# Second layer's prologue rescheduled: router logits before the dt projection, softplus split into phases, routing-weight transposes and second biases interleaved with the shared experts

A Trainium2 kernel in raw Bass, reviewed for correctness before it was run.

## The reference

~~~python
import numpy as np
import jax
import jax.numpy as jnp
def _softmax(x, axis=-1):
    return jax.nn.softmax(x, axis=axis)
def _gelu(x):
    return jax.nn.gelu(x, approximate=True)
def _silu(x):
    return jax.nn.silu(x)
def _sigmoid(x):
    return jax.nn.sigmoid(x)
def _layernorm(x, axis=-1, eps=1e-05):
    m = jnp.mean(x, axis=axis, keepdims=True)
    v = jnp.var(x, axis=axis, keepdims=True)
    return (x - m) / jnp.sqrt(v + eps)
def _scatter_add(tgt, idx, src, axis=0):
    return tgt.at[idx].add(src)
def _segment_sum(src, seg, n):
    return jax.ops.segment_sum(src, seg, n)
kernel_name = 'mk_prb_d2_jaxref_r8_6e8930'
def setup_inputs(seed: int=0):
    np.random.seed(seed)
    _w = jnp.asarray
    def _L0_attn_setup():
        import jax, jax.numpy as jnp
        import numpy as np
        from jax import lax
        B, S, D = (4, 512, 128)
        EPS = 1e-06
        def gate_loop_operator(k, v, q, a):
            def binary_operator(e_i, e_j):
                a_i, kv_i = e_i
                a_j, kv_j = e_j
                return (a_j * a_i, a_j * kv_i + kv_j)
            kv = (k * v).astype(jnp.complex64)
            _, y = lax.associative_scan(binary_operator, (a, kv), axis=1)
            return q * jnp.real(y)
        key = jax.random.key(seed)
        ks = jax.random.split(key, 8)
        std = 0.01
        return {'x': jax.random.normal(ks[0], (B, S, D), dtype=jnp.float32), 'wq': jax.random.normal(ks[1], (D, D), dtype=jnp.float32) * std, 'wk': jax.random.normal(ks[2], (D, D), dtype=jnp.float32) * std, 'wv': jax.random.normal(ks[3], (D, D), dtype=jnp.float32) * std, 'wa': jax.random.normal(ks[4], (D, 2 * D), dtype=jnp.float32) * std, 'wg': jax.random.normal(ks[5], (D, D), dtype=jnp.float32) * std, 'wo': jax.random.normal(ks[6], (D, D), dtype=jnp.float32) * std, 'rms_scale': jnp.ones((D,), dtype=jnp.float32)}
    _L0_attn_in = _L0_attn_setup()
    def _L0_ffn_setup():
        import jax, jax.numpy as jnp
        import numpy as np
        TOP_K = 2
        key = jax.random.key(seed)
        k1, k2, k3, k4 = jax.random.split(key, 4)
        B, S, H, F, E = (2, 256, 128, 352, 8)
        hidden_states = jax.random.normal(k1, (B, S, H), dtype=jnp.float32)
        wqkv = jax.random.normal(k2, (3 * E, H), dtype=jnp.float32) * 0.02
        w1 = jax.random.normal(k3, (E, 2 * F, H), dtype=jnp.float32) * 0.02
        w2 = jax.random.normal(k4, (E, H, F), dtype=jnp.float32) * 0.02
        return {'hidden_states': hidden_states, 'wqkv': wqkv, 'w1': w1, 'w2': w2}
    _L0_ffn_in = _L0_ffn_setup()
    def _L1_attn_setup():
        import jax, jax.numpy as jnp
        import numpy as np
        B, T, H, N = (4, 256, 128, 16)
        DT_MIN, DT_MAX = (0.001, 0.1)
        A_INIT_MIN, A_INIT_MAX = (0.5, 2.0)
        def _inv_softplus(x):
            return x + jnp.log(-jnp.expm1(-x))
        def _reference_tuple_inner(x, A_log, B_mat, C_mat, D_vec, W_dt, b_dt):
            u = x
            A = -jnp.exp(A_log)
            dt = jax.nn.softplus(jnp.einsum('bth,gh->btg', u, W_dt) + b_dt)
            state0 = jnp.zeros((u.shape[0], A_log.shape[0], A_log.shape[1]), dtype=u.dtype)
            def step(state, inp):
                dt_t, u_t = inp
                dtA = dt_t[..., None]
                A_bar = jnp.exp(dtA * A)
                state = A_bar * state + dtA * B_mat * u_t[..., None]
                y_t = jnp.einsum('bhn,hn->bh', state, C_mat) + D_vec * u_t
                return (state, y_t)
            state_final, ys = jax.lax.scan(step, state0, (dt.transpose(1, 0, 2), u.transpose(1, 0, 2)))
            out = ys.transpose(1, 0, 2)
            return (out, state_final)
        key = jax.random.key(seed)
        kx, ka, kb, kc, kw, kdt = jax.random.split(key, 6)
        x = jax.random.normal(kx, (B, T, H), dtype=jnp.float32)
        A_log = jax.random.uniform(ka, (H, N), minval=np.log(A_INIT_MIN), maxval=np.log(A_INIT_MAX), dtype=jnp.float32)
        B_mat = 0.02 * jax.random.normal(kb, (H, N), dtype=jnp.float32)
        C_mat = 0.02 * jax.random.normal(kc, (H, N), dtype=jnp.float32)
        D_vec = jnp.ones((H,), dtype=jnp.float32)
        W_dt = 0.02 * jax.random.normal(kw, (H, H), dtype=jnp.float32)
        b_dt = _inv_softplus(jax.random.uniform(kdt, (H,), minval=DT_MIN, maxval=DT_MAX, dtype=jnp.float32))
        return {'x': x, 'A_log': A_log, 'B_mat': B_mat, 'C_mat': C_mat, 'D_vec': D_vec, 'W_dt': W_dt, 'b_dt': b_dt}
    _L1_attn_in = _L1_attn_setup()
    def _L1_ffn_setup():
        import jax, jax.numpy as jnp
        import numpy as np
        B, S, D = (4, 64, 128)
        E, K, H = (64, 8, 32)
        ES, HS = (2, 256)
        key = jax.random.key(seed)
        ks = jax.random.split(key, 8)
        scale = 0.02
        rn = lambda k, shape, s: jax.random.normal(k, shape, jnp.float32) * s
        return {'x': rn(ks[0], (B, S, D), 1.0), 'router_w': rn(ks[1], (D, E), scale), 'router_b': jnp.zeros((E,), jnp.float32), 'w1': rn(ks[2], (E, D, H), scale), 'b1': jnp.zeros((E, H), jnp.float32), 'w2': rn(ks[3], (E, H, D), scale), 'b2': jnp.zeros((E, D), jnp.float32), 'sw1': rn(ks[4], (ES, D, HS), scale), 'sb1': jnp.zeros((ES, HS), jnp.float32), 'sw2': rn(ks[5], (ES, HS, D), scale), 'sb2': jnp.zeros((ES, D), jnp.float32)}
    _L1_ffn_in = _L1_ffn_setup()
    _d = {'L0_attn_x': _L0_attn_in['x'], 'L0_attn_wq': _L0_attn_in['wq'], 'L0_attn_wk': _L0_attn_in['wk'], 'L0_attn_wv': _L0_attn_in['wv'], 'L0_attn_wa': _L0_attn_in['wa'], 'L0_attn_wg': _L0_attn_in['wg'], 'L0_attn_wo': _L0_attn_in['wo'], 'L0_attn_rms_scale': _L0_attn_in['rms_scale'], 'L0_ffn_wqkv': _L0_ffn_in['wqkv'], 'L0_ffn_w1': _L0_ffn_in['w1'], 'L0_ffn_w2': _L0_ffn_in['w2'], 'L1_attn_A_log': _L1_attn_in['A_log'], 'L1_attn_B_mat': _L1_attn_in['B_mat'], 'L1_attn_C_mat': _L1_attn_in['C_mat'], 'L1_attn_D_vec': _L1_attn_in['D_vec'], 'L1_attn_W_dt': _L1_attn_in['W_dt'], 'L1_attn_b_dt': _L1_attn_in['b_dt'], 'L1_ffn_router_w': _L1_ffn_in['router_w'], 'L1_ffn_router_b': _L1_ffn_in['router_b'], 'L1_ffn_w1': _L1_ffn_in['w1'], 'L1_ffn_b1': _L1_ffn_in['b1'], 'L1_ffn_w2': _L1_ffn_in['w2'], 'L1_ffn_b2': _L1_ffn_in['b2'], 'L1_ffn_sw1': _L1_ffn_in['sw1'], 'L1_ffn_sb1': _L1_ffn_in['sb1'], 'L1_ffn_sw2': _L1_ffn_in['sw2'], 'L1_ffn_sb2': _L1_ffn_in['sb2']}
    _x0 = _d['L0_attn_x']
    _d['L0_attn_x'] = jax.random.normal(jax.random.fold_in(jax.random.key(seed), 1), (4, 512, 128), dtype=_x0.dtype)
    del _x0
    return _d
def reference(L0_attn_x, L0_attn_wq, L0_attn_wk, L0_attn_wv, L0_attn_wa, L0_attn_wg, L0_attn_wo, L0_attn_rms_scale, L0_ffn_wqkv, L0_ffn_w1, L0_ffn_w2, L1_attn_A_log, L1_attn_B_mat, L1_attn_C_mat, L1_attn_D_vec, L1_attn_W_dt, L1_attn_b_dt, L1_ffn_router_w, L1_ffn_router_b, L1_ffn_w1, L1_ffn_b1, L1_ffn_w2, L1_ffn_b2, L1_ffn_sw1, L1_ffn_sb1, L1_ffn_sw2, L1_ffn_sb2):
    def _L0_attn_ref(x, wq, wk, wv, wa, wg, wo, rms_scale):
        import jax, jax.numpy as jnp
        import numpy as np
        from jax import lax
        B, S, D = (4, 512, 128)
        EPS = 1e-06
        def gate_loop_operator(k, v, q, a):
            def binary_operator(e_i, e_j):
                a_i, kv_i = e_i
                a_j, kv_j = e_j
                return (a_j * a_i, a_j * kv_i + kv_j)
            kv = (k * v).astype(jnp.complex64)
            _, y = lax.associative_scan(binary_operator, (a, kv), axis=1)
            return q * jnp.real(y)
        xn = x * lax.rsqrt(jnp.mean(x * x, axis=-1, keepdims=True) + EPS) * rms_scale
        q = xn @ wq
        k = xn @ wk
        v = xn @ wv
        a = xn @ wa
        g = xn @ wg
        a_r, a_i = jnp.split(a, 2, axis=-1)
        a_c = lax.complex(a_r, a_i)
        magnitude = jax.nn.sigmoid(jnp.abs(a_c))
        phase = jnp.angle(a_c)
        a_c = magnitude * jnp.exp(1j * phase)
        y = gate_loop_operator(k, v, q, a_c)
        y = y * jax.nn.silu(g)
        return y @ wo
    def _L0_ffn_ref(hidden_states, wqkv, w1, w2):
        import jax, jax.numpy as jnp
        import numpy as np
        TOP_K = 2
        b, s, h = hidden_states.shape
        E = w1.shape[0]
        mixed = hidden_states @ wqkv.T
        q, k, v = jnp.split(mixed, 3, axis=-1)
        q = q.astype(jnp.float32)
        k = k.astype(jnp.float32)
        v = v.astype(jnp.float32)
        attn = jax.nn.softmax(q[..., :, None] * k[..., None, :], axis=-1)
        logits = jnp.einsum('bsej,bsj->bse', attn, v).reshape(-1, E)
        top_logits, idx = jax.lax.top_k(logits, TOP_K)
        scores = jax.nn.softmax(top_logits.astype(jnp.float32), axis=-1).astype(hidden_states.dtype)
        N = b * s
        x = hidden_states.reshape(N, h)
        token_ids = jnp.repeat(jnp.arange(N), TOP_K)
        expert_ids = idx.reshape(-1)
        x_rep = x[token_ids]
        out = jnp.zeros_like(x_rep)
        for e in range(E):
            h1 = x_rep @ w1[e].T
            a, g = jnp.split(h1, 2, axis=-1)
            he = jax.nn.silu(a) * g @ w2[e].T
            out = out + jnp.where((expert_ids == e)[:, None], he, jnp.zeros((), out.dtype))
        out = out * scores.reshape(-1, 1)
        combined = out.reshape(N, TOP_K, h).sum(axis=1)
        return combined.reshape(b, s, h)
    def _L1_attn_ref(x, A_log, B_mat, C_mat, D_vec, W_dt, b_dt):
        import jax, jax.numpy as jnp
        import numpy as np
        B, T, H, N = (4, 256, 128, 16)
        DT_MIN, DT_MAX = (0.001, 0.1)
        A_INIT_MIN, A_INIT_MAX = (0.5, 2.0)
        def _inv_softplus(x):
            return x + jnp.log(-jnp.expm1(-x))
        def _reference_tuple_inner(x, A_log, B_mat, C_mat, D_vec, W_dt, b_dt):
            u = x
            A = -jnp.exp(A_log)
            dt = jax.nn.softplus(jnp.einsum('bth,gh->btg', u, W_dt) + b_dt)
            state0 = jnp.zeros((u.shape[0], A_log.shape[0], A_log.shape[1]), dtype=u.dtype)
            def step(state, inp):
                dt_t, u_t = inp
                dtA = dt_t[..., None]
                A_bar = jnp.exp(dtA * A)
                state = A_bar * state + dtA * B_mat * u_t[..., None]
                y_t = jnp.einsum('bhn,hn->bh', state, C_mat) + D_vec * u_t
                return (state, y_t)
            state_final, ys = jax.lax.scan(step, state0, (dt.transpose(1, 0, 2), u.transpose(1, 0, 2)))
            out = ys.transpose(1, 0, 2)
            return (out, state_final)
        return _reference_tuple_inner(x, A_log, B_mat, C_mat, D_vec, W_dt, b_dt)[0]
    def _L1_ffn_ref(x, router_w, router_b, w1, b1, w2, b2, sw1, sb1, sw2, sb2):
        import jax, jax.numpy as jnp
        import numpy as np
        B, S, D = (4, 64, 128)
        E, K, H = (64, 8, 32)
        ES, HS = (2, 256)
        b_, s_, d_ = x.shape
        xf = x.reshape(-1, d_)
        probs = jax.nn.softmax(xf @ router_w + router_b, axis=-1)
        tw, ti = jax.lax.top_k(probs, K)
        tw = tw / jnp.sum(tw, axis=-1, keepdims=True)
        def body(acc, p):
            W1, B1, W2, B2, e = p
            h = jax.nn.silu(xf @ W1 + B1) @ W2 + B2
            cw = jnp.sum(jnp.where(ti == e, tw, 0.0), axis=-1)
            return (acc + cw[:, None] * h, None)
        routed, _ = jax.lax.scan(body, jnp.zeros_like(xf), (w1, b1, w2, b2, jnp.arange(w1.shape[0])))
        def shared_mlp(W1, B1, W2, B2):
            return jax.nn.silu(xf @ W1 + B1) @ W2 + B2
        shared = jnp.sum(jax.vmap(shared_mlp)(sw1, sb1, sw2, sb2), axis=0)
        return (routed + shared).reshape(b_, s_, d_)
    x = L0_attn_x
    xn = _layernorm(x, axis=-1)
    x = x + _L0_attn_ref(xn, L0_attn_wq, L0_attn_wk, L0_attn_wv, L0_attn_wa, L0_attn_wg, L0_attn_wo, L0_attn_rms_scale) + _L0_ffn_ref(xn, L0_ffn_wqkv, L0_ffn_w1, L0_ffn_w2)
    xn = _layernorm(x, axis=-1)
    x = x + _L1_attn_ref(xn, L1_attn_A_log, L1_attn_B_mat, L1_attn_C_mat, L1_attn_D_vec, L1_attn_W_dt, L1_attn_b_dt) + _L1_ffn_ref(xn, L1_ffn_router_w, L1_ffn_router_b, L1_ffn_w1, L1_ffn_b1, L1_ffn_w2, L1_ffn_b2, L1_ffn_sw1, L1_ffn_sb1, L1_ffn_sw2, L1_ffn_sb2)
    return x
_drawn_inputs = setup_inputs
def setup_inputs(seed=0):
    import zlib
    import numpy as np
    out = dict(_drawn_inputs(seed))
    spreads = {'L0_attn_rms_scale': (1.0, 0.6),
     'L1_attn_D_vec': (1.0, 0.2),
     'L1_ffn_router_b': (0.0, 0.586),
     'L1_ffn_b1': (0.0, 0.8),
     'L1_ffn_b2': (0.0, 0.442),
     'L1_ffn_sb1': (0.0, 1.916),
     'L1_ffn_sb2': (0.0, 0.334)}
    factors = {'L0_attn_wq': 8.0,
     'L0_attn_wk': 8.0,
     'L0_attn_wv': 8.0,
     'L0_attn_wa': 8.0,
     'L0_attn_wg': 8.0,
     'L0_attn_wo': 8.0,
     'L0_ffn_wqkv': 8.0,
     'L0_ffn_w1': 8.0,
     'L0_ffn_w2': 8.0,
     'L1_attn_A_log': 8.0,
     'L1_attn_B_mat': 64.0,
     'L1_attn_C_mat': 64.0,
     'L1_attn_W_dt': 64.0,
     'L1_attn_b_dt': 64.0,
     'L1_ffn_router_w': 3.553,
     'L1_ffn_w1': 8.0,
     'L1_ffn_w2': 8.0,
     'L1_ffn_sw1': 5.927}
    for name, (base, spread) in spreads.items():
        noise = np.random.default_rng([zlib.crc32(name.encode()), seed]).standard_normal(out[name].shape)
        drawn = base * np.exp(spread * noise) if base else spread * noise
        out[name] = jnp.asarray(drawn.astype(out[name].dtype))
    for name, factor in factors.items():
        out[name] = (out[name] * factor).astype(out[name].dtype)
    return out
~~~

## The kernel before

This version passed the check below.

Parts that the change does not touch are left out, as marked.

~~~python
import math
from contextlib import ExitStack
import concourse.bass as bass
from concourse import mybir
ALU = mybir.AluOpType
ACT = mybir.ActivationFunctionType
AX = mybir.AxisListType.X
F32 = mybir.dt.float32
F32R = mybir.dt.float32r
BF16 = mybir.dt.bfloat16
P = 128
TB = 512
ROUND_TURN = 1.5 * 2.0 ** 10
ROUND_INT = 1.5 * 2.0 ** 23
V_RMS, V_D, V_BDT, V_SB2, V_SB1, V_B1 = 0, 1, 2, 3, 5, 9
N_VEC = 25
class Chain:
    def __init__(self, eng, sem, at=0):
        self.eng, self.sem, self.base, self.n = eng, sem, at, 0
    def __call__(self, ins):
        ins.then_inc(self.sem, 1)
        self.n += 1
# ... lines 23 to 25 left out
def program(nc, x, wq, wk, wv, wa, wg, wo, rms_scale, wqkv, w1, w2, A_log, B_mat, C_mat, D_vec, W_dt, b_dt,
            router_w, router_b, rw1, rb1, rw2, rb2, sw1, sb1, sw2, sb2, out):
    NB, T, D = x.shape
    NTOK = NB * T
    NT = NTOK // P
    TPB = TB // P
    E0, F2, _ = w1.shape
    F = F2 // 2
    FT = [(s, min(P, F - s)) for s in range(0, F, P)]
    NF = len(FT)
    E1, _, H1 = rw1.shape
    GE = P // H1
    NG = E1 // GE
    NS = A_log.shape[1]
    ES, _, HS = sw1.shape
    NSH = ES * HS // P
    LN_EPS, RMS_EPS = 1e-5, 1e-6
# ... lines 43 to 47 left out
    with ExitStack() as ctx:
        def sb(name, shape, dt=F32):
            return ctx.enter_context(nc.sbuf_tensor(name, shape, dt))
        def sem(name):
            return ctx.enter_context(nc.semaphore(name))
# ... lines 53 to 105 left out
        at = {n: sb(f"at_{n}", [P, TB]) for n in (
            "k", "kv", "ar", "ai", "sq", "m2", "mag", "decay", "theta", "neg", "q", "s0", "s1")}
        u_t = xr_tok[:].rearrange("p a b -> p (a b)")
        y_t = xn_tok[:].rearrange("p a b -> p (a b)")
        dt_t = sb("dt_t", [P, NTOK])
        win_t = sb("win_t", [P, NTOK])
        cwt = sb("cwt", [P, TB])
        cw_b2 = sb("cw_b2", [E1, 2, TB])
        cw_hm = sb("cw_hm", [P, NTOK], BF16)
        cw_l = sb("cw_l", [P, NTOK], BF16)
# ... lines 116 to 120 left out
        psum = ctx.enter_context(nc.psum_tensor("psum", [P, 8, TB], F32))
        ps = [psum[:, n, :] for n in range(8)]
        x_in = [sem(f"x_in{b}") for b in range(NB)]
        turn_in, proj_in, late_in = sem("turn_in"), sem("proj_in"), sem("late_in")
        e_in = [sem(f"e_in{j}") for j in range(2)]
        g_in = [sem(f"g_in{j}") for j in range(2)]
        g_w2_in = [sem(f"g_w2_in{j}") for j in range(2)]
        dve_own, act_own, pool_own = sem("dve_own"), sem("act_own"), sem("pool_own")
        out_done = sem("out_done")
        consts_ready = sem("consts_ready")
        var_ready, root_ready = sem("var_ready"), sem("root_ready")
        tok_ready = sem("tok_ready")
        small_turned, small_copied = sem("small_turned"), sem("small_copied")
        weights_split = sem("weights_split")
        turned, hi_ready, lo_ready = sem("turned"), sem("hi_ready"), sem("lo_ready")
        qkv_made, qkv_copied = sem("qkv_made"), sem("qkv_copied")
        r0_arg, r0_exp = sem("r0_arg"), sem("r0_exp")
        e_turned, e_copied, e_split, w2_ready = sem("e_turned"), sem("e_copied"), sem("e_split"), sem("w2_ready")
        a_made, g_made, silu_done, gated = sem("a_made"), sem("g_made"), sem("silu_done"), sem("gated")
        o_made, o_added = sem("o_made"), sem("o_added")
        att_pe, att_act, att_dve = sem("att_pe"), sem("att_act"), sem("att_dve")
        u_ready = sem("u_ready")
        dt_made, sp_exp, sp_poly, win_ready = sem("dt_made"), sem("sp_exp"), sem("sp_poly"), sem("win_ready")
        logits_made, r1_arg, r1_exp = sem("logits_made"), sem("r1_arg"), sem("r1_exp")
        cw_ready, cw_turned, cw_copied, cw_split = sem("cw_ready"), sem("cw_turned"), sem("cw_copied"), sem("cw_split")
        sh_made, sh_silu, sh_used, b2_used = sem("sh_made"), sem("sh_silu"), sem("sh_used"), sem("b2_used")
        g_split, h_made, cwx_made = sem("g_split"), sem("h_made"), sem("cwx_made")
        tanh_done, c1_done, hid_done, g_out = sem("tanh_done"), sem("c1_done"), sem("hid_done"), sem("g_out")
        decay_ready, scanned, weighted, y_added = sem("decay_ready"), sem("scanned"), sem("weighted"), sem("y_added")
        y_done, sum_ready, sum_turned, x2_ready = (
            sem("y_done"), sem("sum_ready"), sem("sum_turned"), sem("x2_ready"))
        def product(pe, acc, w_hi, w_lo, m_hi, m_lo):
            pe.matmul(acc, w_hi, m_hi, start=True, stop=False)
            pe.matmul(acc, w_lo, m_hi, start=False, stop=False)
            return pe.matmul(acc, w_hi, m_lo, start=False, stop=True)
        def blk(buf, b):
            return buf[:, b * TB:(b + 1) * TB]
        act_passed, pool_passed = sem("act_passed"), sem("pool_passed")
        NBLK = NB
        EPI = 2
        STEPS = EPI * NBLK * NF
        OUTS = EPI * NBLK
        N_ATT_PE, N_ATT_ACT, N_ATT_DVE = 7, 15, 29
        GPI = 2
        GSTEPS = GPI * NBLK
        hid_ring = [hid[:, r, 0, :] for r in range(2)]
        c1_ring = [hid[:, r, 1, :] for r in range(2)]
        RING = 4
        decay_ring = [at[n] for n in ("k", "kv", "m2", "mag")]
        state_ring = [at[n] for n in ("ar", "ai", "decay", "theta")]
        term_ring = [at[n] for n in ("sq", "neg")]
        softplus_bufs = [[at[n] for n in names] for names in (
            ("s0", "s1", "q"), ("m2", "decay", "mag"), ("k", "kv", "ar"), ("ai", "neg", "sq"))]
        A = {n: a[:, :] for n, a in at.items()}
        block = ctx.enter_context(nc.Block())
        @block.sync
        def _(sp):
            def load_expert(e, j):
                for half in range(2):
                    r0 = half * F
                    sp.dma_start(e_raw1[j][:, half * NF:half * NF + 2, :],
                                 w1[e, r0:r0 + 2 * P, :].rearrange("... (c p) d -> ... p c d", p=P)
                                 ).then_inc(e_in[j], 16)
                    sp.dma_start(e_raw1[j][0:FT[2][1], half * NF + 2, :],
                                 w1[e, r0 + 2 * P:r0 + F, :]).then_inc(e_in[j], 16)
                sp.dma_start(e_raw2[j][:, :], w2[e, :, :]).then_inc(e_in[j], 16)
# ... lines 187 to 195 left out
            for b in range(NB):
                sp.dma_start(res[:, b * TPB:(b + 1) * TPB, :], x_v[:, b * TPB:(b + 1) * TPB, :]).then_inc(x_in[b], 16)
                if b == 0:
                    sp.dma_start(turn_raw[0:3 * E0, 0, :], wqkv).then_inc(turn_in, 16)
                    sp.dma_start(turn_raw[:, 1, :], W_dt).then_inc(turn_in, 16)
                    sp.dma_start(vec_raw[V_RMS:V_RMS + 1, :], row(rms_scale)).then_inc(turn_in, 16)
                    sp.dma_start(vec_raw[V_D:V_D + 1, :], row(D_vec)).then_inc(turn_in, 16)
                    sp.dma_start(vec_raw[V_BDT:V_BDT + 1, :], row(b_dt)).then_inc(turn_in, 16)
                    sp.dma_start(vec_raw[V_SB2:V_SB2 + ES, :], sb2).then_inc(turn_in, 16)
                    sp.dma_start(vec_raw[V_SB1:V_SB1 + NSH, :], sb1.rearrange("e (c h) -> (e c) h", h=P)
                                 ).then_inc(turn_in, 16)
                    sp.dma_start(vec_raw[V_B1:V_B1 + NG, :], rb1.rearrange("(g e) h -> g (e h)", e=GE)
# ... lines 208 to 214 left out
            load_expert(1, 1)
            sp.dma_start(rout_raw[:, :], router_w).then_inc(late_in, 16)
            sp.dma_start(rbias[:, :], row(router_b).to_broadcast([P, E1])).then_inc(late_in, 16)
            sp.dma_start(sw1_raw[:, :, :], sw1.rearrange("e d h -> d e h")).then_inc(late_in, 16)
            sp.dma_start(sw2_sb[:, :, :], sw2.rearrange("e (c h) d -> h (e c) d", h=P)).then_inc(late_in, 16)
            sp.dma_start(b2_sb[:, :], rb2).then_inc(late_in, 16)
            for n, w in enumerate((A_log, B_mat, C_mat)):
                sp.dma_start(ssm_raw[:, n, :], w).then_inc(late_in, 16)
            load_group(0, 0)
            load_group(1, 1)
# ... lines 225 to 241 left out
        def _(pool):
# ... lines 243 to 259 left out
            split(proj_raw[:, :, :], proj_hi[:, :, :], proj_lo[:, :, :])
            pool.nop().then_inc(weights_split, 1)
            own(pool.memset(sel[:, :], 0.0))
            sel_v = sel[:, :].rearrange("p (c h) -> p c h", h=H1)
# ... lines 264 to 273 left out
            for j in range(EPI):
                pool.wait_ge(e_copied, 2 * j + 2)
                expert_w1(j)
                expert_w2(j)
            pool.wait_ge(late_in, 16 * 8)
            split(rout_raw[:, :], rout_hi[:, :], rout_lo[:, :])
            split(sw1_raw[:, :, :], sw1_hi[:, :, :], sw1_lo[:, :, :])
            own(pool.tensor_tensor(ssm_cb[:, :], ssm_raw[:, 1, :], ssm_raw[:, 2, :], ALU.mult))
            pool.nop().then_inc(weights_split, 1)
            def split_group(j):
                split(g_raw1[j][:, :, :].rearrange("p e h -> p (e h)"), g_hi[j][:, :], g_lo[j][:, :])
# ... lines 285 to 301 left out
            for b in range(NBLK):
                pool.wait_ge(sp_exp, b + 1)
                e, _, p = softplus_bufs[b]
                own(pool.tensor_scalar(p[:, :], e[:, :], -1.0 / 4, 1.0 / 3, ALU.mult, ALU.add))
# ... lines 306 to 309 left out
                own(pool.tensor_tensor(p[:, :], p[:, :], e[:, :], ALU.mult))
                pool.nop().then_inc(sp_poly, 1)
            pool.wait_ge(cw_turned, NBLK)
            own(pool.tensor_scalar(y_t, u_t, vec_t[:, V_D:V_D + 1], 0.0, ALU.mult, ALU.add))
            n0 = own.base + own.n
# ... lines 315 to 338 left out
        def _(act):
# ... lines 340 to 343 left out
            for b in range(NBLK):
                act.wait_ge(turned, b + 1)
                act.activation(blk(xn_hi, b), ps[b][:, :], ACT.Copy).then_inc(hi_ready, 1)
            def copy_w1(j, before):
                act.wait_ge(e_turned, before + 1)
# ... lines 349 to 356 left out
            for b in range(NBLK):
                act.wait_ge(turned, NBLK + b + 1)
                act.activation(blk(xr_hi, b), ps[4 + b][:, :], ACT.Identity,
                               scale=vec_t[:, V_RMS:V_RMS + 1]).then_inc(hi_ready, 1)
            own = Chain(act, act_own)
            act.wait_ge(consts_ready, 2)
# ... lines 363 to 365 left out
            for n in range(2):
                act.wait_ge(r0_arg, n + 1)
                if n == 0:
                    act.activation(pair[:, :, :], pair[:, :, :], ACT.Exp).then_inc(r0_exp, 1)
                else:
                    act.activation(rsm[:, 1, :, :], rsm[:, 1, :, :], ACT.Exp).then_inc(r0_exp, 1)
            act.nop().then_inc(silu_done, 2)
            act.nop().then_inc(att_act, 1)
            n0 = own.n
            def turn(i, last):
# ... lines 376 to 382 left out
                def attention(s):
# ... lines 384 to 407 left out
                    if s == 16:
                        dve_step(18)
                        att(act.activation(A["m2"], A["theta"], ACT.Abs))
                        att(act.activation(A["mag"], A["theta"], ACT.Sin, scale=math.pi))
                        att(act.activation(A["k"], A["m2"], ACT.Sin, scale=-math.pi, bias=half_pi[:, 0:1]))
                        att(act.activation(A["theta"], A["mag"], ACT.Square))
                for s in range(STEPS):
                    M = FT[s % NF][1]
# ... lines 416 to 429 left out
                        act.wait_ge(e_split, i * EPI + 2)
                        copy_w1(1, copied + 2)
                    if s == 21:
                        act.wait_ge(w2_ready, i * EPI + 2)
                        copy_w2(1, copied + 2, 7)
                assert att.n == N_ATT_ACT
            with act.Fori(0, NB - 1) as i:
                turn(i, False)
            turn(NB - 1, True)
            own = Chain(act, act_own, n0 + (NB - 1) * 3 * EPI)
            act.wait_ge(late_in, 16 * 8)
            act.wait_ge(var_ready, 3)
            act.activation(nrm[:, 1, :], nrm[:, 0, :], ACT.Sqrt).then_inc(root_ready, 1)
            for b in range(NBLK):
                act.wait_ge(turned, 2 * NBLK + b + 1)
                act.activation(blk(u_t, b), ps[b][:, :], ACT.Copy).then_inc(u_ready, 1)
            own(act.activation(ssm_a[:, :], ssm_raw[:, 0, :], ACT.Exp))
            own(act.activation(ssm_a[:, :], ssm_a[:, :], ACT.Copy, scale=-1.0))
            own(act.activation(b1_half[:, :], vec_t[:, V_B1:V_B1 + NG], ACT.Copy, scale=0.5))
            for b in range(NBLK):
                e, l, _ = softplus_bufs[b]
                act.wait_ge(dt_made, b + 1)
                own(act.activation(blk(dt_t, b), ps[4 + b][:, :], ACT.Identity, bias=vec_t[:, V_BDT:V_BDT + 1]))
                own(act.activation(e[:, :], blk(dt_t, b), ACT.Abs))
                own(act.activation(e[:, :], e[:, :], ACT.Exp, scale=-1.0))
                own(act.activation(l[:, :], e[:, :], ACT.Ln, bias=1.0))
                act.nop().then_inc(sp_exp, 1)
            for c in range(NSH * NBLK):
                k, tb = divmod(c, NBLK)
                if c == NSH * NBLK // 4:
                    act.wait_ge(r1_arg, 1)
                    act.activation(pair[:, :, :], pair[:, :, :], ACT.Exp).then_inc(r1_exp, 1)
                act.wait_ge(sh_made, c + 1)
                if c >= 2:
                    act.wait_ge(sh_used, c - 1)
                act.activation(hid[:, c % 2, 2, :], ps[2 + c % 2][:, :], ACT.Silu,
                               bias=vec_t[:, V_SB1 + k:V_SB1 + k + 1]).then_inc(sh_silu, 1)
            for b in range(NBLK):
                act.wait_ge(cw_turned, b + 1)
                if b >= 2:
                    act.wait_ge(b2_used, b - 1)
                act.activation(cw_b2[:, b % 2, :], ps[b % 2][0:E1, :], ACT.Copy, scale=2.0).then_inc(cw_copied, 1)
            act.activation(nrm[:, 5, 0:1], nrm[:, 0, 0:1], ACT.Exp)
            act.nop().then_inc(tanh_done, 2)
            act.nop().then_inc(weighted, RING)
            def decay(i, s):
                act.wait_ge(scanned, i * GSTEPS + s + 1)
                act.nop().then_inc(act_passed, 1)
                act.activation(decay_ring[s % RING][:, :], blk(dt_t, s % NBLK), ACT.Exp,
                               scale=ssm_a[:, bass.ds(i * GPI + s // NBLK, 1)]).then_inc(decay_ready, 1)
            def group_turn(i, last):
                for s in range(GSTEPS):
                    g = i * GPI + s // NBLK
                    act.wait_ge(h_made, i * GSTEPS + s + 1)
                    act.wait_ge(c1_done, i * GSTEPS + s + 1)
                    act.nop().then_inc(act_passed, 1)
                    act.activation(sil[:, s % 2, :], ps[s % 2][:, :], ACT.Tanh, scale=0.5,
                                   bias=b1_half[:, bass.ds(g, 1)]).then_inc(tanh_done, 1)
                    if s + 2 < GSTEPS:
                        decay(i, s + 2)
# ... lines 490 to 493 left out
                    act.nop().then_inc(act_passed, 1)
                    act.activation(term_ring[s % 2][:, :], state_ring[s % RING][:, :], ACT.Copy,
                                   scale=ssm_cb[:, bass.ds(g, 1)]).then_inc(weighted, 1)
            act.wait_ge(win_ready, NBLK)
            for s in range(2):
                decay(0, s)
# ... lines 500 to 503 left out
        def _(dve):
            own = Chain(dve, dve_own)
            def norm_stats(layer):
                for t in range(NT):
                    if layer == 0 and t % TPB == 0:
                        dve.wait_ge(x_in[t // TPB], 16)
                    dve.bn_stats(stats[:, t, :], res[:, t, :]).then_inc(dve_own, 1)
                own.n += NT
# ... lines 512 to 544 left out
            for b in range(NBLK):
                dve.wait_ge(hi_ready, b + 1)
                dve.tensor_tensor(blk(xn_lo, b), ps[b][:, :], blk(xn_hi, b).bitcast(F32), ALU.subtract
                                  ).then_inc(lo_ready, 1)
# ... lines 549 to 551 left out
            for b in range(NBLK):
                dve.wait_ge(hi_ready, NBLK + b + 1)
                dve.scalar_tensor_tensor(blk(xr_lo, b), ps[4 + b][:, :], vec_t[:, V_RMS:V_RMS + 1],
                                         blk(xr_hi, b).bitcast(F32), ALU.mult, ALU.subtract).then_inc(lo_ready, 1)
            def over_e(a):
                return a[:, :, :, None].to_broadcast([P, NT, E0, E0])
# ... lines 558 to 591 left out
            with dve.Fori(0, NB) as i:
# ... lines 593 to 597 left out
                def attention(s):
# ... lines 599 to 646 left out
                    if s == 23:
                        pe_step(7)
                        dve.wait_ge(o_added, i * OUTS + OUTS + 1)
                        r = res[:, bass.ds(i * TPB, TPB), :].rearrange("p t d -> p (t d)")
                        att(dve.tensor_tensor(r, r, ps[6][:, :], ALU.add))
                def add_output(o):
                    j, tb = divmod(o, NBLK)
                    dve.wait_ge(o_made, i * OUTS + o + 3)
                    dve.wait_ge(o_added, i * OUTS + o + 1)
                    for n in range(TPB):
                        t = tb * TPB + n
                        ins = dve.scalar_tensor_tensor(
                            res[:, t, :], ps[4 + o % 2][:, n * P:(n + 1) * P],
                            score0[:, t, bass.ds(i * EPI + j, 1)], res[:, t, :], ALU.mult, ALU.add)
                    ins.then_inc(o_added, 1)
                for s in range(STEPS):
                    tb, ft = divmod(s % (NBLK * NF), NF)
                    M = FT[ft][1]
                    dve.wait_ge(g_made, i * STEPS + s + 1)
                    dve.wait_ge(silu_done, i * STEPS + s + 3)
                    dve.wait_ge(o_made, i * OUTS + s // NF + 1)
                    dve.tensor_tensor(hid[0:M, tb % 2, ft, :], sil[0:M, s % 2, :], ps[2 + s % 2][0:M, :],
                                      ALU.mult).then_inc(gated, 1)
                    if s % NF == 2 and s >= 5:
                        add_output((s - 5) // NF)
                    attention(s)
                add_output(OUTS - 1)
                assert att.n == N_ATT_DVE
            dve.wait_ge(o_added, NB * OUTS + 2)
            own.wait()
            norm_stats(1)
            dve.wait_ge(root_ready, 3)
            own(dve.reciprocal(nrm[:, 2, :], nrm[:, 1, :]))
            for t in range(NT):
                dve.tensor_scalar(xn_tok[:, t, :], res[:, t, :], mv[:, t, 0:1], nrm[:, 2, t:t + 1],
                                  ALU.subtract, ALU.mult).then_inc(tok_ready, 1)
            for b in range(NBLK):
                dve.wait_ge(u_ready, b + 1)
                own(dve.tensor_copy(blk(xn_hi, b), blk(u_t, b)))
                dve.nop().then_inc(hi_ready, 1)
                dve.tensor_tensor(blk(xn_lo, b), blk(u_t, b), blk(xn_hi, b).bitcast(F32), ALU.subtract
                                  ).then_inc(lo_ready, 1)
            dve.wait_ge(late_in, 16 * 8)
            top = rsm[:, 0, :, :]
            half_tiles = NT // 2
            for n in range(2):
                dve.wait_ge(logits_made, n + 1)
                own(dve.tensor_tensor(pair[:, n * half_tiles:(n + 1) * half_tiles, :],
                                      ps[n][:, :].rearrange("p (t e) -> p t e", e=E1),
                                      rbias[:, None, :].to_broadcast([P, half_tiles, E1]), ALU.add))
            for t in range(NT):
                dve.max(top[:, t, :], pair[:, t, :]).then_inc(dve_own, 1)
            own.n += NT
            own.wait()
            for t in range(NT):
                dve.match_replace(pair2[:, t, :], top[:, t, :], pair[:, t, :], -3.0e38).then_inc(dve_own, 1)
            own.n += NT
            own.wait()
            own(dve.tensor_tensor(pair2[:, :, :], pair[:, :, :], pair2[:, :, :], ALU.not_equal))
            own(dve.tensor_tensor(pair[:, :, :], pair[:, :, :], top[:, :, 0:1].to_broadcast([P, NT, E1]), ALU.subtract))
            dve.nop().then_inc(r1_arg, 1)
            dve.wait_ge(r1_exp, 1)
            own(dve.tensor_tensor(pair[:, :, :], pair[:, :, :], pair2[:, :, :], ALU.mult))
            own(dve.tensor_reduce(rrow[:, 0, :], pair[:, :, :], AX, ALU.add))
            own(dve.reciprocal(rrow[:, 1, :], rrow[:, 0, :]))
            own(dve.tensor_scalar(rrow[:, 1, :], rrow[:, 1, :], 0.5, None, ALU.mult))
            dve.wait_ge(turned, 3 * NBLK)
            for n in range(2):
                own(dve.tensor_tensor(xn_tok[:, :, n * E1:(n + 1) * E1], pair[:, :, :],
                                      rrow[:, 1, :, None].to_broadcast([P, NT, E1]), ALU.mult))
            dve.nop().then_inc(cw_ready, 1)
            for b in range(NBLK):
                dve.wait_ge(cw_turned, b + 1)
                dve.wait_ge(cw_copied, b + 1)
                own(dve.tensor_copy(blk(cw_hm, b), ps[b % 2][:, :]))
                own(dve.tensor_tensor(cwt[:, :], ps[b % 2][:, :], blk(cw_hm, b), ALU.subtract))
                own(dve.tensor_copy(cw_mid[:, :], cwt[:, :]))
                own(dve.tensor_tensor(cw_l[0:E1, b * TB:(b + 1) * TB], cwt[0:E1, :], cw_mid[0:E1, :], ALU.subtract))
                own(dve.tensor_copy(cw_hm[E1:P, b * TB:(b + 1) * TB], cw_mid[E1:P, :]))
                dve.nop().then_inc(cw_split, 1)
            for b in range(NBLK):
                e, l, p = softplus_bufs[b]
                mask = at["theta"]
                dve.wait_ge(sp_exp, b + 1)
                dve.wait_ge(sp_poly, b + 1)
                own(dve.tensor_scalar(mask[:, :], e[:, :], 2.0 ** -6, None, ALU.is_lt))
                own(dve.copy_predicated(l[:, :], mask[:, :].bitcast(mybir.dt.uint32), p[:, :]))
                own(dve.scalar_tensor_tensor(blk(dt_t, b), blk(dt_t, b), 0.0, l[:, :], ALU.max, ALU.add))
                own(dve.tensor_tensor(blk(win_t, b), blk(dt_t, b), blk(u_t, b), ALU.mult))
                dve.nop().then_inc(win_ready, 1)
            dve.nop().then_inc(c1_done, 2)
            dve.nop().then_inc(hid_done, 2)
            dve.nop().then_inc(scanned, RING)
            def scan(i, s):
                dve.wait_ge(decay_ready, i * GSTEPS + s + 1)
                dve.wait_ge(weighted, i * GSTEPS + s + 1)
                dve.tensor_tensor_scan(state_ring[s % RING][:, :], decay_ring[s % RING][:, :],
                                       blk(win_t, s % NBLK), 0.0, ALU.mult, ALU.add).then_inc(scanned, 1)
            def group_turn(i, last):
                for s in range(GSTEPS):
                    g = i * GPI + s // NBLK
                    c = i * GSTEPS + s
                    dve.wait_ge(tanh_done, c + 3)
                    dve.wait_ge(cwx_made, c + 1)
                    dve.wait_ge(hid_done, c + 1)
                    dve.scalar_tensor_tensor(c1_ring[s % 2], sil[:, s % 2, :], 1.0, ps[2 + s % 2][:, :],
# ... lines 753 to 758 left out
                    dve.wait_ge(g_out, c + 1)
                    dve.scalar_tensor_tensor(hid_ring[s % 2], ps[s % 2][:, :], vec_t[:, bass.ds(g + V_B1, 1)],
                                             c1_ring[s % 2], ALU.add, ALU.mult).then_inc(hid_done, 1)
            scan(0, 0)
# ... lines 763 to 767 left out
            for b in range(NBLK):
                own(dve.scalar_tensor_tensor(blk(y_t, b), ps[4 + b][:, :], sb2_sum[:, 0:1], blk(y_t, b),
                                             ALU.add, ALU.add))
                dve.nop().then_inc(sum_ready, 1)
            for b in range(NBLK):
                dve.wait_ge(sum_turned, b + 1)
                r = res[:, b * TPB:(b + 1) * TPB, :].rearrange("p t d -> p (t d)")
                dve.tensor_tensor(r, r, ps[b][:, :], ALU.add).then_inc(x2_ready, 1)
        @block.tensor
        def _(pe):
# ... lines 778 to 782 left out
            def turn_tiles(src, bank, first):
                for t in range(NT):
                    pe.wait_ge(tok_ready, first + t + 1)
                    ins = pe.transpose(ps[bank + t // TPB][:, (t % TPB) * P:(t % TPB + 1) * P], src[:, t, :], ident[:, :])
                    if t % TPB == TPB - 1:
                        ins.then_inc(turned, 1)
            turn_tiles(xn_tok, 0, 0)
            pe.wait_ge(small_copied, 1)
            turn_tiles(xr_tok, 4, NT)
            pe.wait_ge(hi_ready, NBLK)
            pe.wait_ge(lo_ready, NBLK)
            for t in range(NT):
                ins = product(pe, ps[0][:, t * 3 * E0:(t + 1) * 3 * E0],
                              xn_hi[:, t * P:(t + 1) * P], xn_lo[:, t * P:(t + 1) * P],
                              turn_hi[:, 0, 0:3 * E0], turn_lo[:, 0, 0:3 * E0])
            ins.then_inc(qkv_made, 1)
            def turn_w1(j, loads):
                pe.wait_ge(e_in[j], loads)
                for half in range(2):
                    for n, (f0, m) in enumerate(FT):
                        ins = pe.transpose(ps[6 + half][:, f0:f0 + m], e_raw1[j][0:m, half * NF + n, :],
                                           ident[0:m, 0:m])
                ins.then_inc(e_turned, 1)
            def turn_w2(j, before, bank):
                pe.wait_ge(e_copied, before + 1)
                for n, (f0, m) in enumerate(FT):
                    ins = pe.transpose(ps[bank][0:m, n * P:(n + 1) * P], e_raw2[j][:, f0:f0 + m], ident[:, :])
                ins.then_inc(e_turned, 1)
            pe.wait_ge(hi_ready, 2 * NBLK)
            pe.wait_ge(lo_ready, 2 * NBLK)
            for j in range(EPI):
# ... lines 814 to 817 left out
            def hidden(i, s):
# ... lines 819 to 824 left out
                product(pe, ps[s % 2][0:m, :], e_hi[j][:, f0:f0 + m], e_lo[j][:, f0:f0 + m],
                        blk(xn_hi, tb), blk(xn_lo, tb)).then_inc(a_made, 1)
                pe.wait_ge(gated, i * STEPS + s + 1)
                product(pe, ps[2 + s % 2][0:m, :], e_hi[j][:, F + f0:F + f0 + m], e_lo[j][:, F + f0:F + f0 + m],
                        blk(xn_hi, tb), blk(xn_lo, tb)).then_inc(g_made, 1)
            def output(i, o):
                j, tb = divmod(o, NBLK)
# ... lines 832 to 835 left out
                for n in range(TPB):
                    for ft, (f0, m) in enumerate(FT):
                        ins = pe.matmul(ps[4 + o % 2][:, n * P:(n + 1) * P],
                                        hid[0:m, tb % 2, ft, n * P:(n + 1) * P], e_w2[j][0:m, ft, :],
                                        start=(ft == 0), stop=(ft == NF - 1))
                ins.then_inc(o_made, 1)
            def attention(i, s, last):
                def project(n, bank):
# ... lines 844 to 880 left out
                if s == 22:
                    act_step(7)
                    dve_step(28)
                    if not last:
                        pe.wait_ge(e_copied, copied + 3)
                    for n in range(TPB):
                        ins = pe.matmul(ps[6][:, n * P:(n + 1) * P], at["kv"][:, n * P:(n + 1) * P], wo_sb[:, :],
                                        start=True, stop=True)
                    ins.then_inc(att_pe, 1)
            pe.wait_ge(weights_split, 1)
            pe.wait_ge(qkv_copied, 1)
            pe.nop().then_inc(o_made, 2)
            AHEAD = 2
            for s in range(AHEAD):
                hidden(0, s)
            def turn(i, last):
                for s in range(STEPS):
                    attention(i, s, last)
                    if s + AHEAD < STEPS:
                        hidden(i, s + AHEAD)
                    elif not last:
                        hidden(i + 1, s + AHEAD - STEPS)
                    if s % NF == NF - 1:
                        output(i, s // NF)
            with pe.Fori(0, NB - 1) as i:
                turn(i, False)
            turn(NB - 1, True)
            turn_tiles(xn_tok, 0, 2 * NT)
            for b in range(NBLK):
                pe.wait_ge(hi_ready, 2 * NBLK + b + 1)
                pe.wait_ge(lo_ready, 2 * NBLK + b + 1)
                product(pe, ps[4 + b][:, :], turn_hi[:, 1, :], turn_lo[:, 1, :], blk(xn_hi, b), blk(xn_lo, b)
                        ).then_inc(dt_made, 1)
            pe.wait_ge(weights_split, 2)
            pe.wait_ge(late_in, 16 * 8)
            for t in range(NT):
                ins = product(pe, ps[t // 8][:, (t % 8) * E1:(t % 8 + 1) * E1],
                              xn_hi[:, t * P:(t + 1) * P], xn_lo[:, t * P:(t + 1) * P], rout_hi[:, :], rout_lo[:, :])
                if t % 8 == 7:
                    ins.then_inc(logits_made, 1)
            def shared_in(c):
                k, tb = divmod(c, NBLK)
                e, n = divmod(k, HS // P)
                if c >= 2:
                    pe.wait_ge(sh_silu, c - 1)
                product(pe, ps[2 + c % 2][:, :], sw1_hi[:, e, n * P:(n + 1) * P], sw1_lo[:, e, n * P:(n + 1) * P],
                        blk(xn_hi, tb), blk(xn_lo, tb)).then_inc(sh_made, 1)
            def shared_out(c):
                k, tb = divmod(c, NBLK)
                pe.wait_ge(sh_silu, c + 1)
                if k == 0:
                    pe.wait_ge(sp_exp, tb + 1)
                pe.matmul(ps[4 + tb][:, :], sw2_sb[:, k, :], hid[:, c % 2, 2, :], start=(k == 0), stop=False,
                          skip_group_check=True).then_inc(sh_used, 1)
            shared_in(0)
            for c in range(NSH * NBLK):
                if c + 1 < NSH * NBLK:
                    shared_in(c + 1)
                shared_out(c)
            pe.wait_ge(cw_ready, 1)
            for b in range(NBLK):
                if b >= 2:
                    pe.wait_ge(cw_copied, b - 1)
                    pe.wait_ge(cw_split, b - 1)
                for n in range(TPB):
                    ins = pe.transpose(ps[b % 2][:, n * P:(n + 1) * P], xn_tok[:, b * TPB + n, :], ident[:, :])
                ins.then_inc(cw_turned, 1)
            for b in range(NBLK):
                pe.wait_ge(cw_copied, b + 1)
                pe.matmul(ps[4 + b][:, :], b2_sb[:, :], cw_b2[:, b % 2, :], start=False, stop=False,
                          skip_group_check=True).then_inc(b2_used, 1)
            pe.wait_ge(cw_split, NBLK)
            def expert_in(i, s):
                j, tb = divmod(s, NBLK)
                if tb == 0:
                    pe.wait_ge(g_split, i * GPI + j + 1)
                pe.wait_ge(hid_done, i * GSTEPS + s + 1)
                product(pe, ps[s % 2][:, :], g_hi[j][:, :], g_lo[j][:, :], blk(xn_hi, tb), blk(xn_lo, tb)
                        ).then_inc(h_made, 1)
                pe.wait_ge(c1_done, i * GSTEPS + s + 1)
                w = sel[:, bass.ds((i * GPI + j) * P, P)]
                pe.matmul(ps[2 + s % 2][:, :], w, blk(cw_hm, tb), start=True, stop=False)
                pe.matmul(ps[2 + s % 2][:, :], w, blk(cw_l, tb), start=False, stop=True).then_inc(cwx_made, 1)
            def expert_out(i, s, last):
                j, tb = divmod(s, NBLK)
                if tb == 0:
                    pe.wait_ge(g_w2_in[j], i * 16 + 16)
                pe.wait_ge(hid_done, i * GSTEPS + s + 3)
                pe.matmul(ps[4 + tb][:, :], g_w2[j][:, :], hid_ring[s % 2], start=False,
                          stop=last and j == GPI - 1, skip_group_check=True).then_inc(g_out, 1)
            pe.nop().then_inc(g_out, 2)
# ... lines 972 to 983 left out
            for b in range(NBLK):
                pe.wait_ge(sum_ready, b + 1)
                for n in range(TPB):
                    ins = pe.transpose(ps[b][:, n * P:(n + 1) * P], y_t[:, b * TB + n * P:b * TB + (n + 1) * P],
                                       ident[:, :])
                ins.then_inc(sum_turned, 1)
_INS = ['L0_attn_x', 'L0_attn_wq', 'L0_attn_wk', 'L0_attn_wv', 'L0_attn_wa', 'L0_attn_wg', 'L0_attn_wo',
        'L0_attn_rms_scale', 'L0_ffn_wqkv', 'L0_ffn_w1', 'L0_ffn_w2', 'L1_attn_A_log', 'L1_attn_B_mat',
# ... lines 992 to 994 left out
def kernel(**inputs):
# ... lines 996 to 1001 left out
    for name in _INS:
        a = _np.ascontiguousarray(inputs[name])
        arrays[f"in_{name}"] = a
        args.append(nc.dram_tensor(f"in_{name}", a.shape, _mybir.dt.from_np(a.dtype), kind="ExternalInput").ap())
    x = arrays["in_L0_attn_x"]
    args.append(nc.dram_tensor("out_0", x.shape, _mybir.dt.from_np(x.dtype), kind="ExternalOutput").ap())
# ... lines 1008 to 1011 left out
~~~

## The change

The change shortens the serial stretch between the second layernorm and the routed-expert loop. ScalarE now rounds `xn_hi` itself. TensorE computes router logits block by block before the dt products, so the top-k on VectorE starts sooner. Softplus runs in phases, with `dt_left` freeing the PSUM banks early and `sp_log` covering the logarithm. The routing-weight transposes, copies and second-bias matmuls are placed at fixed steps `CW_STEPS` inside the shared-expert loop, and VectorE alternates weight splitting with softplus.

~~~diff
--- before.py
+++ after.py
@@ -138,10 +138,10 @@
         e_turned, e_copied, e_split, w2_ready = sem("e_turned"), sem("e_copied"), sem("e_split"), sem("w2_ready")
         a_made, g_made, silu_done, gated = sem("a_made"), sem("g_made"), sem("silu_done"), sem("gated")
         o_made, o_added = sem("o_made"), sem("o_added")
         att_pe, att_act, att_dve = sem("att_pe"), sem("att_act"), sem("att_dve")
-        u_ready = sem("u_ready")
-        dt_made, sp_exp, sp_poly, win_ready = sem("dt_made"), sem("sp_exp"), sem("sp_poly"), sem("win_ready")
+        dt_made, dt_left, sp_exp, sp_log = sem("dt_made"), sem("dt_left"), sem("sp_exp"), sem("sp_log")
+        sp_poly, win_ready = sem("sp_poly"), sem("win_ready")
         logits_made, r1_arg, r1_exp = sem("logits_made"), sem("r1_arg"), sem("r1_exp")
         cw_ready, cw_turned, cw_copied, cw_split = sem("cw_ready"), sem("cw_turned"), sem("cw_copied"), sem("cw_split")
         sh_made, sh_silu, sh_used, b2_used = sem("sh_made"), sem("sh_silu"), sem("sh_used"), sem("b2_used")
         g_split, h_made, cwx_made = sem("g_split"), sem("h_made"), sem("cwx_made")
@@ -160,8 +160,9 @@
         EPI = 2
         STEPS = EPI * NBLK * NF
         OUTS = EPI * NBLK
         N_ATT_PE, N_ATT_ACT, N_ATT_DVE = 7, 15, 29
+        CW_STEPS = (1, 2, 7, 8)
         GPI = 2
         GSTEPS = GPI * NBLK
         hid_ring = [hid[:, r, 0, :] for r in range(2)]
         c1_ring = [hid[:, r, 1, :] for r in range(2)]
@@ -441,35 +442,42 @@
             act.wait_ge(var_ready, 3)
             act.activation(nrm[:, 1, :], nrm[:, 0, :], ACT.Sqrt).then_inc(root_ready, 1)
             for b in range(NBLK):
                 act.wait_ge(turned, 2 * NBLK + b + 1)
-                act.activation(blk(u_t, b), ps[b][:, :], ACT.Copy).then_inc(u_ready, 1)
+                own(act.activation(blk(u_t, b), ps[b][:, :], ACT.Copy))
+                act.activation(blk(xn_hi, b), blk(u_t, b), ACT.Copy).then_inc(hi_ready, 1)
             own(act.activation(ssm_a[:, :], ssm_raw[:, 0, :], ACT.Exp))
             own(act.activation(ssm_a[:, :], ssm_a[:, :], ACT.Copy, scale=-1.0))
             own(act.activation(b1_half[:, :], vec_t[:, V_B1:V_B1 + NG], ACT.Copy, scale=0.5))
-            for b in range(NBLK):
-                e, l, _ = softplus_bufs[b]
+            act.wait_ge(r1_arg, 1)
+            act.activation(pair[:, :, :], pair[:, :, :], ACT.Exp).then_inc(r1_exp, 1)
+            for b in range(NBLK):
                 act.wait_ge(dt_made, b + 1)
                 own(act.activation(blk(dt_t, b), ps[4 + b][:, :], ACT.Identity, bias=vec_t[:, V_BDT:V_BDT + 1]))
+                act.nop().then_inc(dt_left, 1)
+            for b in range(NBLK):
+                e = softplus_bufs[b][0]
                 own(act.activation(e[:, :], blk(dt_t, b), ACT.Abs))
                 own(act.activation(e[:, :], e[:, :], ACT.Exp, scale=-1.0))
-                own(act.activation(l[:, :], e[:, :], ACT.Ln, bias=1.0))
                 act.nop().then_inc(sp_exp, 1)
+            for b in range(NBLK):
+                e, l, _ = softplus_bufs[b]
+                act.activation(l[:, :], e[:, :], ACT.Ln, bias=1.0).then_inc(sp_log, 1)
+            def copy_cw(b):
+                act.wait_ge(cw_turned, b + 1)
+                if b >= 2:
+                    act.wait_ge(b2_used, b - 1)
+                act.activation(cw_b2[:, b % 2, :], ps[b % 2][0:E1, :], ACT.Copy, scale=2.0).then_inc(cw_copied, 1)
             for c in range(NSH * NBLK):
                 k, tb = divmod(c, NBLK)
-                if c == NSH * NBLK // 4:
-                    act.wait_ge(r1_arg, 1)
-                    act.activation(pair[:, :, :], pair[:, :, :], ACT.Exp).then_inc(r1_exp, 1)
+                for b, at_step in enumerate(CW_STEPS):
+                    if c == at_step:
+                        copy_cw(b)
                 act.wait_ge(sh_made, c + 1)
                 if c >= 2:
                     act.wait_ge(sh_used, c - 1)
                 act.activation(hid[:, c % 2, 2, :], ps[2 + c % 2][:, :], ACT.Silu,
                                bias=vec_t[:, V_SB1 + k:V_SB1 + k + 1]).then_inc(sh_silu, 1)
-            for b in range(NBLK):
-                act.wait_ge(cw_turned, b + 1)
-                if b >= 2:
-                    act.wait_ge(b2_used, b - 1)
-                act.activation(cw_b2[:, b % 2, :], ps[b % 2][0:E1, :], ACT.Copy, scale=2.0).then_inc(cw_copied, 1)
             act.activation(nrm[:, 5, 0:1], nrm[:, 0, 0:1], ACT.Exp)
             act.nop().then_inc(tanh_done, 2)
             act.nop().then_inc(weighted, RING)
             def decay(i, s):
@@ -680,11 +688,9 @@
             for t in range(NT):
                 dve.tensor_scalar(xn_tok[:, t, :], res[:, t, :], mv[:, t, 0:1], nrm[:, 2, t:t + 1],
                                   ALU.subtract, ALU.mult).then_inc(tok_ready, 1)
             for b in range(NBLK):
-                dve.wait_ge(u_ready, b + 1)
-                own(dve.tensor_copy(blk(xn_hi, b), blk(u_t, b)))
-                dve.nop().then_inc(hi_ready, 1)
+                dve.wait_ge(hi_ready, 2 * NBLK + b + 1)
                 dve.tensor_tensor(blk(xn_lo, b), blk(u_t, b), blk(xn_hi, b).bitcast(F32), ALU.subtract
                                   ).then_inc(lo_ready, 1)
             dve.wait_ge(late_in, 16 * 8)
             top = rsm[:, 0, :, :]
@@ -714,27 +720,32 @@
             for n in range(2):
                 own(dve.tensor_tensor(xn_tok[:, :, n * E1:(n + 1) * E1], pair[:, :, :],
                                       rrow[:, 1, :, None].to_broadcast([P, NT, E1]), ALU.mult))
             dve.nop().then_inc(cw_ready, 1)
-            for b in range(NBLK):
+            def split_cw(b):
                 dve.wait_ge(cw_turned, b + 1)
                 dve.wait_ge(cw_copied, b + 1)
                 own(dve.tensor_copy(blk(cw_hm, b), ps[b % 2][:, :]))
                 own(dve.tensor_tensor(cwt[:, :], ps[b % 2][:, :], blk(cw_hm, b), ALU.subtract))
                 own(dve.tensor_copy(cw_mid[:, :], cwt[:, :]))
                 own(dve.tensor_tensor(cw_l[0:E1, b * TB:(b + 1) * TB], cwt[0:E1, :], cw_mid[0:E1, :], ALU.subtract))
                 own(dve.tensor_copy(cw_hm[E1:P, b * TB:(b + 1) * TB], cw_mid[E1:P, :]))
                 dve.nop().then_inc(cw_split, 1)
-            for b in range(NBLK):
+            def softplus(b):
                 e, l, p = softplus_bufs[b]
                 mask = at["theta"]
-                dve.wait_ge(sp_exp, b + 1)
+                dve.wait_ge(sp_log, b + 1)
                 dve.wait_ge(sp_poly, b + 1)
                 own(dve.tensor_scalar(mask[:, :], e[:, :], 2.0 ** -6, None, ALU.is_lt))
                 own(dve.copy_predicated(l[:, :], mask[:, :].bitcast(mybir.dt.uint32), p[:, :]))
                 own(dve.scalar_tensor_tensor(blk(dt_t, b), blk(dt_t, b), 0.0, l[:, :], ALU.max, ALU.add))
                 own(dve.tensor_tensor(blk(win_t, b), blk(dt_t, b), blk(u_t, b), ALU.mult))
                 dve.nop().then_inc(win_ready, 1)
+            for half in (0, 2):
+                split_cw(half)
+                split_cw(half + 1)
+                softplus(half)
+                softplus(half + 1)
             dve.nop().then_inc(c1_done, 2)
             dve.nop().then_inc(hid_done, 2)
             dve.nop().then_inc(scanned, RING)
             def scan(i, s):
@@ -905,20 +916,21 @@
             with pe.Fori(0, NB - 1) as i:
                 turn(i, False)
             turn(NB - 1, True)
             turn_tiles(xn_tok, 0, 2 * NT)
+            pe.wait_ge(weights_split, 2)
+            pe.wait_ge(late_in, 16 * 8)
             for b in range(NBLK):
                 pe.wait_ge(hi_ready, 2 * NBLK + b + 1)
                 pe.wait_ge(lo_ready, 2 * NBLK + b + 1)
+                for t in range(b * TPB, (b + 1) * TPB):
+                    ins = product(pe, ps[t // 8][:, (t % 8) * E1:(t % 8 + 1) * E1],
+                                  xn_hi[:, t * P:(t + 1) * P], xn_lo[:, t * P:(t + 1) * P], rout_hi[:, :], rout_lo[:, :])
+                if b % 2:
+                    ins.then_inc(logits_made, 1)
+            for b in range(NBLK):
                 product(pe, ps[4 + b][:, :], turn_hi[:, 1, :], turn_lo[:, 1, :], blk(xn_hi, b), blk(xn_lo, b)
                         ).then_inc(dt_made, 1)
-            pe.wait_ge(weights_split, 2)
-            pe.wait_ge(late_in, 16 * 8)
-            for t in range(NT):
-                ins = product(pe, ps[t // 8][:, (t % 8) * E1:(t % 8 + 1) * E1],
-                              xn_hi[:, t * P:(t + 1) * P], xn_lo[:, t * P:(t + 1) * P], rout_hi[:, :], rout_lo[:, :])
-                if t % 8 == 7:
-                    ins.then_inc(logits_made, 1)
             def shared_in(c):
                 k, tb = divmod(c, NBLK)
                 e, n = divmod(k, HS // P)
                 if c >= 2:
@@ -928,28 +940,34 @@
             def shared_out(c):
                 k, tb = divmod(c, NBLK)
                 pe.wait_ge(sh_silu, c + 1)
                 if k == 0:
-                    pe.wait_ge(sp_exp, tb + 1)
+                    pe.wait_ge(dt_left, tb + 1)
                 pe.matmul(ps[4 + tb][:, :], sw2_sb[:, k, :], hid[:, c % 2, 2, :], start=(k == 0), stop=False,
                           skip_group_check=True).then_inc(sh_used, 1)
-            shared_in(0)
-            for c in range(NSH * NBLK):
-                if c + 1 < NSH * NBLK:
-                    shared_in(c + 1)
-                shared_out(c)
-            pe.wait_ge(cw_ready, 1)
-            for b in range(NBLK):
+            def turn_cw(b):
+                pe.wait_ge(cw_ready, 1)
                 if b >= 2:
                     pe.wait_ge(cw_copied, b - 1)
                     pe.wait_ge(cw_split, b - 1)
                 for n in range(TPB):
                     ins = pe.transpose(ps[b % 2][:, n * P:(n + 1) * P], xn_tok[:, b * TPB + n, :], ident[:, :])
                 ins.then_inc(cw_turned, 1)
-            for b in range(NBLK):
+            def second_biases(b):
                 pe.wait_ge(cw_copied, b + 1)
                 pe.matmul(ps[4 + b][:, :], b2_sb[:, :], cw_b2[:, b % 2, :], start=False, stop=False,
                           skip_group_check=True).then_inc(b2_used, 1)
+            shared_in(0)
+            for c in range(NSH * NBLK):
+                for b, at_step in enumerate(CW_STEPS):
+                    if c == at_step:
+                        turn_cw(b)
+                if c + 1 < NSH * NBLK:
+                    shared_in(c + 1)
+                shared_out(c)
+                for b, at_step in enumerate(CW_STEPS):
+                    if c == max(at_step, NBLK) + 1 + b % 2:
+                        second_biases(b)
             pe.wait_ge(cw_split, NBLK)
             def expert_in(i, s):
                 j, tb = divmod(s, NBLK)
                 if tb == 0:
~~~

## The check

The check is the build for the chip, then a run in the instruction-level simulator with its race detector on. The run must end, and the outputs must be finite and agree with the reference within bounds. The ways it can end:

A. it passes
B. a data race: two accesses to the same memory (SBUF, PSUM or DRAM) that nothing orders, a PSUM bank conflict among them
C. a semaphore race: a wait that different increments can meet, or an increment or clear that is not ordered with a wait and can change what the wait sees
D. deadlock or hang: instructions wait on each other for ever, whether the build finds the cycle, the simulator stops, or the run times out
E. NaN or inf turns up in an output or on the way
F. wrong values: finite, but they differ from the reference by more than the check allows
G. a read of memory that was never written or still holds another tile's data, or an access out of bounds
H. the build refuses the kernel: no space, an operand or instruction that the hardware rules do not allow, or a check of the builder such as low-precision accumulation
I. the chip stops the program with an error

## The review, before the run

Sizes: NBLK=4, TPB=4, NT=16, E1=64, and 16 shared steps.

**Interleaved cw pipeline (least trusted place).** TensorE runs `turn_cw(0..3)` at c=1, 2, 7, 8. `c == max(at_step, NBLK) + 1 + b % 2` places `second_biases` at c=5, 6, 8, 10.
- c=1: ScalarE's `copy_cw(0)` waits `cw_turned` 1. TensorE reaches that after `shared_out(0)`, which needs only `sh_silu` 1 and `dt_left` 1, both already issued.
- c=2: the same pattern holds with `sh_silu` 2.
- c=7: `turn_cw(2)` needs `cw_copied` 1 and `cw_split` 1. VectorE runs `split_cw(0)`, `split_cw(1)` first, so neither depends on softplus. `copy_cw(2)` needs `b2_used` 1, issued at c=5.
- c=8: `turn_cw(3)` needs 2 and 2. `copy_cw(3)` needs `b2_used` 2, issued at c=6. `second_biases(2)` needs `cw_copied` 3, from c=7.
- c=10: `second_biases(3)` needs `cw_copied` 4, from c=8.
- VectorE's `softplus(0)` and `softplus(1)` sit before `split_cw(2)`. They need `sp_log` and `sp_poly`. ScalarE finished every Ln before the shared loop, and the Pool polynomials wait only on `sp_exp`. There is no cycle.

**PSUM.**
- Banks 0–1: logits for block b wait `hi_ready` 9+b, which follows ScalarE's own-waited read of `ps[b]`. Blocks 2–3 write `ps[1]` after `hi_ready` 11, so `ps[1]` is already drained. VectorE's logit reads finish before `cw_ready`, which every `turn_cw` awaits. Reuse of a bank waits for both its readers.
- Banks 2–3: `shared_in(0)` follows `hi_ready` 12, so u blocks 2–3 have been read.
- Banks 4–7: the dt product still follows `lo_ready`. `shared_out` with k=0 waits `dt_left` tb+1, incremented after `own(...)` has waited for the read of `ps[4 + b]`. Every bank gets `start=True` by c=3, and the first `second_biases` comes at c=5, so no later start clears a bias already added. By the Trainium skill's page "PSUM — Partial Sum Buffer", a start clears only its own bank, and these groups have one bank each.

**SBUF.**
- `xn_hi`: the new ScalarE write follows `turned` 2·NBLK+b+1, after all layer-0 matmuls in TensorE order. It reads `u_t` after an own wait. VectorE waits `hi_ready` before reading both, so dropping `u_ready` loses no edge.
- Softplus buffers: `sp_exp` now precedes Ln, but Pool uses e and p, not l, and the visible Pool lines write only p. Ln and Pool share e as readers. VectorE touches l after `sp_log`. The buffers are recycled by `decay` after `win_ready` 4, and by `scan` on VectorE later still.
- `mask` in `theta` is reused by own-chained VectorE instructions only.
- `xn_tok`/`y_t`: Pool still waits `cw_turned` 4, meaning all four transposes are done. That now comes at c=8, but the shared loop reads no `xn_tok`.
- `cw_b2`: two slots, guarded by `b2_used` b−1.
- `pair`: the Exp still sits between `r1_arg` and `r1_exp`. ScalarE waits on `r1_arg` before dt, but the logits do not need dt, so this cannot block.

**Semaphores.** `hi_ready` is now incremented by ScalarE alone, 12 times in order. `dt_left` and `sp_log` each get four ordered increments. `act_own` gains four counts and loses four, and the chain counts relatively anyway. `cw_split` reaches 4 before the expert loop.

**Layout, dtypes, numerics.** The ScalarE Copy into `xn_hi` is the form layer 0 already uses. Logit tile indices are unchanged, and `logits_made` fires after blocks 1 and 3. Only the fp32 summation order of the biases moves. No new buffer or uninitialised read appears.

**Residual risk.** `cw_mid` and some Pool lines are not shown. An alias of `cw_mid` with shared-expert data, or a hidden reliance on `cw_turned` meaning "shared loop over", would now race. The visible allocations give no sign of either.

Chances: A 90%, B 4%, C 1%, D 2%, E 0.5%, F 1.5%, G 0.5%, H 0.5%, I 0%.

Forecast: A.

## The result

The version passed the check.

## Why

The before version passed, and the version after the change passed too. No failing run or partial run is shown, so the slips below are reasoned and not run.

**Top-k against the shared loop.**
- TensorE's c=1 opens with `turn_cw(0)`, which has `pe.wait_ge(cw_ready, 1)`. VectorE sends `cw_ready` only after `dve.wait_ge(r1_exp, 1)`.
- ScalarE now issues that Exp before the dt copies, behind `act.wait_ge(r1_arg, 1)`. `r1_arg` needs the logits and the loaded inputs, which wait on nothing that follows on ScalarE.
- Had the Exp stayed at `c == NSH * NBLK // 4`, which is step 4, the engines would have locked. ScalarE stops at step 1 in `copy_cw(0)` for `cw_turned` 1, and its Exp comes later in its code. TensorE waits at c=1 for `cw_ready`, and VectorE waits before that for `r1_exp`.

**The steps (1, 2, 7, 8).**
- `second_biases(0)` and `second_biases(1)` come after `shared_out(5)` and `shared_out(6)`, which need `sh_silu` 6 and 7 from ScalarE's steps 5 and 6.
- `copy_cw(2)` and `copy_cw(3)` wait for `b2_used` 1 and 2 at the heads of steps 7 and 8, so the needed Silus are already issued.
- With the other entries unchanged, a third entry of 5 would have hung. `copy_cw(2)` would stand before step 5's Silu, and `second_biases(0)` would wait behind `shared_out(5)` for that Silu. The margin is one step.

**PSUM banks 0 and 1.**
- `split_cw` waits for `cw_copied` before it reads, so for each block ScalarE's read of the bank ends before VectorE's begins.
- `turn_cw(2)` and `turn_cw(3)` wait for both `cw_copied` and `cw_split`, so a bank is rewritten only after both readers.
- The logits enter `ps[0]` after `hi_ready` 9 and `ps[1]` after 11. By then ScalarE's copies of those banks into `u_t` are done.

**PSUM banks 4 to 7.**
- A k=0 matmul with `start=True` overwrites the dt product. `pe.wait_ge(dt_left, tb + 1)` holds it until ScalarE's `own(...)` read is over. `shared_out` also waits for `sh_silu` c+1, and ScalarE's first shared Silu follows all four dt reads in its code. That already orders the two, and `dt_left` is a second guard.
- All four starts are issued by c=3 and the first bias matmul at c=5, so no start discards a bias. A bias issued before its bank's start would have been lost, giving finite wrong values.

**Dropping `u_ready`.** ScalarE writes `u_t` under `own`, then writes `xn_hi` with `.then_inc(hi_ready, 1)`. Waiting for `hi_ready` therefore covers both. `xn_hi` itself is free because `turned` 9 and up come from transposes that follow every layer-0 matmul in TensorE order.

**Softplus in phases.** The four e, l, p triples name twelve different buffers, with `theta` left for the mask, so four blocks can be live together. VectorE changes l only after `sp_log`. Reusing one e buffer for two blocks would have let block 1's Abs and Exp overwrite block 0's e before its Ln.

**Not settled.** The end of `Chain`, the allocation of `cw_mid` and parts of Pool are among the lines left out. That `own(...)` waits is inferred from the before version, which follows it with bare `nop` increments and passed. The result also does not tell how much time the change saves.

## On a chip

The simulator pass does not measure ScalarE's table error on the chip for Exp, Ln, Silu and Tanh; the Trainium skill's page "ScalarE: Activation LUTs" gives a measured maximum of 165 ULP for `exp` on inputs in [1,2), and the check did not run this kernel on a chip. The `nop` increments of `dt_left` and `sp_exp` are no completion signal by themselves, by the page "PSUM — Partial Sum Buffer". They are sound there only if `own(...)` waits for the instruction before, which rests on lines left out and on the code's usage.

## The review in hindsight

The forecast was right. The deciding step was counting the interleaved steps on each engine: biases at c=5, 6, 8, 10 against copies at steps 1, 2, 7, 8, with the `cw_split` and `b2_used` values for each. Showing that no `start=True` follows a bias matmul in its bank closed one way to wrong values.

Two gaps remain, neither of them harmful. For c=1 the review says that `shared_out(0)` "needs only `sh_silu` 1 and `dt_left` 1", which is what TensorE passes before `turn_cw(0)`. It does not follow `turn_cw(0)`'s own wait for `cw_ready` back through `r1_exp`. That chain is what makes moving the Exp out of step 4 necessary, and the review treats the Exp in relation to `pair` and dt, not to the shared loop.

It also takes "`own(...)` has waited" as given while the end of `Chain` is left out. The before version's `own(...)` followed by a bare `nop` increment supports the reading. The review does not give that ground.

## What to carry to other kernels

When work is moved from after a loop into it, list each engine's steps in order and check that the producer of every wait does not itself need an instruction that stands after that wait, following the chain through every engine back to the one that waits. Check accumulation groups bank by bank: on trn2 a matmul with the start flag clears the written-bits of its bank in the quadrants it writes, so check that no such matmul falls between the parts of a sum still being built there. When one semaphore replaces two, make sure its increment follows completion of both writes. A `nop` increment meant to signal completion needs a completion wait or an explicit drain in front of it.
